# A change to a kernel

A Trainium2 kernel in raw Bass. Each change is traced through the code before it is run; then its result is given, and at the end why.

## The inputs

From the reference program:

~~~python
kernel_name = 'mk_early_fusion_d1_tok_img512_r4_7e329e'
~~~

The reference program's inputs, by name, type and shape:

~~~text
x: float32 [8, 1, 128, 128]
txt: float32 [8, 128, 128]
L0_tok_W1_w: float32 [128, 256]
L0_tok_W1_b: float32 [128]
L0_tok_W1_sw: float32 [128, 256]
L0_tok_W1_sb: float32 [128]
L0_tok_W2_w: float32 [128, 256]
L0_tok_W2_b: float32 [128]
L0_tok_W2_sw: float32 [128, 256]
L0_tok_W2_sb: float32 [128]
L0_tok_W3_w: float32 [128, 128]
L0_tok_W3_b: float32 [128]
L0_tok_eps_in1: float32 [256]
L0_tok_eps_out1: float32 [128]
L0_tok_eps_in2: float32 [256]
L0_tok_eps_out2: float32 [128]
L0_attn_Wq: float32 [128, 256]
L0_attn_bq: float32 [256]
L0_attn_Wk: float32 [128, 256]
L0_attn_bk: float32 [256]
L0_attn_Wv: float32 [128, 128]
L0_attn_bv: float32 [128]
L0_ffn_gate_w: float32 [8, 128]
L0_ffn_w1: float32 [8, 512, 128]
L0_ffn_w2: float32 [8, 128, 512]
L0_ffn_w3: float32 [8, 512, 128]
L0_ffn_sw1: float32 [512, 128]
L0_ffn_sw2: float32 [128, 512]
~~~

## The kernel

This version passes the check below. Parts that the changes do not touch are left out, as marked.

~~~python
import math
import numpy as np
import concourse.bass as bass
from concourse import mybir
from contextlib import ExitStack
B, IMG_SIDE, PATCH = 8, 128, 16
SIDE = IMG_SIDE // PATCH
N_IMG, N_TXT = SIDE * SIDE, 128
SEQ = N_IMG + N_TXT
D = 128
T = B * SEQ // 128
PAIRS = B // 2
TJ = 3
PT = TJ * 128
HEADS, DH = 8, 16
HS = 2 * HEADS
HSC = 8
LAM = 0.5
KC = PATCH * PATCH // 128
E, I = 8, 512
IC = I // 128
SLOT_TILES = (B * SEQ + E * 127) // 128
EPS = 1e-5
NPART = 3
K_PARTS = (0, 1, 2, 0, 1, 0)
Q_PARTS = (0, 0, 0, 1, 1, 2)
SROWS = 16 * len(K_PARTS)
SHALF = SEQ - 128
# ... lines 29 to 40 left out
def build_kernel(nc, xT, txt, wn, npack, rows, wpack, cpack, w13, w2, out):
# ... lines 42 to 47 left out
    split_dram = nc.dram_tensor("split_scratch", [4 * PAIRS, NPART, 128, PT], BF16, kind="Internal").ap()
# ... lines 49 to 51 left out
    with ctx:
        def sb(name, shape, dt=F32):
            return ctx.enter_context(nc.sbuf_tensor(name, shape, dt))
        def sem(name):
            return ctx.enter_context(nc.semaphore(name))
        bank = [ctx.enter_context(nc.psum_tensor(f"bank{i}", [128, 512], F32)) for i in range(8)]
        NST = 3
# ... lines 59 to 74 left out
        def C(name):
            return c_sb[:, CC[name]]
        def N(name):
            return np_sb[:, NC_[name]]
        ident = C("ident")
# ... lines 80 to 86 left out
        bq4 = sb("bq4", [128, 2])
# ... lines 88 to 102 left out
        NF = 4
        f_ring = sb("f_ring", [128, NF, PT])
        r1, r1v = sb("r1", [128, PT]), sb("r1v", [128, PT])
        parts = sb("parts", [128, NF, NPART, PT], BF16)
# ... lines 107 to 115 stand in the diff
        rs = sb("rs", [128, TJ, HS])
        o1 = sb("o1", [128, TJ, HS, DH])
        o2 = sb("o2", [128, TJ * D])
        lg = sb("lg", [128, T, E])
        mxl = sb("mxl", [128, T])
        oh = sb("oh", [128, T, E])
# ... lines 122 to 127 stand in the diff
        incl = sb("incl", [128, E])
        base = sb("base", [128, E])
        one8 = sb("one8", [128, E])
# ... lines 131 to 136 left out
        spaces = {"stack": [words, 0], "exp": [p_ring[:, :, :, :, :].rearrange("p a g s q -> p (a g s q)"), 0]}
# ... lines 138 to 146 left out
        xs = carve("exp", NX, XW)
        xsT = carve("exp", 2, D)
# ... lines 149 to 156 left out
        ld_x, ld_wn, ld_rows, ld_wp, ld_c, ld_txt, ld_np = [sem(f"ld_{n}") for n in ("x", "wn", "rows", "wp", "c", "txt", "np")]
        ld_exp = sem("ld_exp")
        dve_step, pool_step, act_step = sem("dve_step"), sem("pool_step"), sem("act_step")
        noise_done, diag_done, eo_mm = sem("noise_done"), sem("diag_done"), sem("eo_mm")
        noisy = sem("noisy")
        tok_mm = sem("tok_mm")
        gm_done = sem("gm_done")
        ex_done = sem("ex_done")
        act_done = sem("act_done")
        h_mm = sem("h_mm")
        hn_ready = sem("hn_ready")
        tr_done = sem("tr_done")
        hnT_done = sem("hnT_done")
        bq_done = sem("bq_done")
        misc_ready = sem("misc_ready")
        out_read = sem("out_read")
        f_done = sem("f_done")
        hi_done = sem("hi_done")
        split_done = [sem(f"split_done{i}") for i in range(NF)]
        split_wr = [sem(f"split_wr{i}") for i in range(NF)]
        stack_ld = [[sem(f"stack_ld{i}{c}") for c in range(2)] for i in range(NST)]
        max_ld = [[sem(f"max_ld{i}{c}") for c in range(2)] for i in range(NST)]
        init_done = sem("init_done")
# ... lines 180 to 186 stand in the diff
        zero_done, xs_zeroed, scattered = sem("zero_done"), sem("xs_zeroed"), sem("scattered")
        sh_mm, sh_act, sh_y, sh_add = [sem(n) for n in ("sh_mm", "sh_act", "sh_y", "sh_add")]
        xs_ld = [sem(f"xs_ld{i}") for i in range(NX)]
        x_tr, x_cp, up_a, up_b, silu_done, gated, g_tr, g_cp, y_mm, y_cp = [sem(n) for n in (
            "x_tr", "x_cp", "up_a", "up_b", "silu_done", "gated", "g_tr", "g_cp", "y_mm", "y_cp")]
# ... lines 192 to 205 stand in the diff
        UP_BANKS, GT_BANK, XT_BANK, Y_BANKS, RANK_BANK = ((2, 3), (6, 7)), 1, 4, (5, 0), 4
        def mbank(item):
            return bank[6 + misc_no[item] % 2]
        def evacuated(item):
            kind, p, n = item
            if kind == "proj":
                return (f_done, 4 * p + n + 1) if n < 4 else (v_done, p + 1)
            return (mx_evac, 2 * p + n + 1) if kind == "max" else (out_read, TJ * p + n + 1)
        def batches(j):
            return {0: [(0, 128, 0)], 1: [(0, SHALF, 0), (SHALF, 128 - SHALF, 1)], 2: [(0, 128, 1)]}[j]
        block = ctx.enter_context(nc.Block())
        @block.sync
        def _(sp):
            sp.dma_start(np_sb[:, :], npack).then_inc(ld_np, 16)
            sp.dma_start(c_sb[:, :], cpack).then_inc(ld_c, 16)
            sp.dma_start(wn_sb, wn).then_inc(ld_wn, 16)
            sp.dma_start(x_sb, xT).then_inc(ld_x, 16)
            sp.dma_start(rows_sb[:, :, :], rows.to_broadcast([128, 2, 128])).then_inc(ld_rows, 16)
            sp.dma_start(wp_sb[:, :], wpack).then_inc(ld_wp, 16)
            for b in range(B):
                p, odd = divmod(b, 2)
                if odd:
                    sp.dma_start(h[:, TJ * p + 2, :], txt[b, :, :]).then_inc(ld_txt, 16)
                else:
                    sp.dma_start(h[N_IMG:128, TJ * p, :], txt[b, 0:128 - N_IMG, :]).then_inc(ld_txt, 16)
                    sp.dma_start(h[0:SHALF, TJ * p + 1, :], txt[b, 128 - N_IMG:128, :]).then_inc(ld_txt, 16)
            def store_parts(r):
# ... lines 233 to 274 stand in the diff
                sp.dma_start(w13_sb[:, e, :, :], w13[e, :, :, :]).then_inc(ld_exp, 16)
                sp.dma_start(w2_sb[:, e, :, :], w2[e, :, :, :]).then_inc(ld_exp, 16)
            def load_xs(t):
                if t >= NX:
                    sp.wait_ge(x_tr, t - NX + 1)
                    sp.wait_ge(id_done, t - NX + 1)
                sp.dma_start(xs[:, t % NX, :], xs_dram[128 * t:128 * (t + 1), :]).then_inc(xs_ld[t % NX], 16)
            base_v = base_dram.rearrange("(t p) d -> p t d", p=128)
            for tc in range(2):
                sp.wait_ge(sh_add, tc + 1)
                sp.dma_start(base_v[:, 4 * tc:4 * tc + 4, :], h[:, 4 * tc:4 * tc + 4, :]).then_inc(base_st, 16)
            sp.wait_ge(scattered, 16 * T)
            for t in range(NX):
                load_xs(t)
            sp.wait_ge(sh_add, 3)
            sp.dma_start(base_v[:, 8:12, :], h[:, 8:12, :]).then_inc(base_st, 16)
# ... lines 291 to 293 left out
        def _(pool):
            steps = [0]
            def link(ins):
                steps[0] += 1
                ins.then_inc(pool_step, 1)
                pool.wait_ge(pool_step, steps[0])
# ... lines 300 to 302 left out
            def ones_rows(b):
                if b == NST - 1:
                    pool.wait_ge(h_mm, 2)
                pool.memset(k_st[b][SROWS:SROWS + NPART, :, :], 1.0).then_inc(ones_done, 1)
                pool.wait_ge(ones_done, b + 1)
            def split(r):
                pool.wait_ge(f_done, r + 1)
                pool.wait_ge(hi_done, r + 1)
                f, pr = f_ring[:, r % NF, :], parts[:, r % NF, :, :]
                link(pool.tensor_tensor(r1[:, :], f, pr[:, 0, :], ALU.subtract))
# ... lines 313 to 339 stand in the diff
                pool.indirect_dma_start(out=xs_dram, out_offset=bass.IndirectOffsetOnAxis(ap=slot_u[:, t:t + 1], axis=0),
                                        in_=hn[:, t, :], in_offset=None).then_inc(scattered, 16)
            def index(t):
                return bass.IndirectOffsetOnAxis(ap=id_u[:, t:t + 1], axis=0)
            def gather_base(t):
# ... lines 345 to 350 left out
                pool.indirect_dma_start(out=y_base[:, t % NY, :], out_offset=None, in_=base_dram, in_offset=index(t),
                                        bounds_check=B * SEQ - 1, oob_is_err=False).then_inc(based[t % NY], 16)
            gather_base(0)
            gather_base(1)
            for t in range(SLOT_TILES):
                pool.wait_ge(y_cp, t + 1)
                pool.indirect_dma_start(out=out, out_offset=index(t), in_=y_sb[:, t % NY, :], in_offset=None,
                                        bounds_check=B * SEQ - 1, oob_is_err=False).then_inc(stored[t % NY], 16)
# ... lines 359 to 363 left out
        def _(act):
            for half in range(2):
                act.wait_ge(gm_done, half + 1)
                c = slice(HALF_TOK * half, HALF_TOK * (half + 1))
                act.activation(ex[:, c], gm[:, c], ACT.Exp).then_inc(ex_done, 1)
            def copy_hnT(n):
# ... lines 370 to 414 stand in the diff
            evac_max(0, 1)
# ... lines 416 to 435 stand in the diff
            copy_hnT(PAIRS + 2)
            def gelu(k):
                act.wait_ge(sh_mm, k + 1)
# ... lines 439 to 441 left out
                act.activation(a_sh[:, tc % 2, ic, :], bank[SH_BANKS[k % 4]][:, :], ACT.Gelu).then_inc(sh_act, 1)
            for k in range(4):
                gelu(k)
            copy_hnT(PAIRS + 3)
            for k in range(4, 3 * IC):
                gelu(k)
            def silu(t):
# ... lines 449 to 451 left out
                act.activation(sA[:, t % 2, :], bank[UP_BANKS[0][t % 2]][:, :], ACT.Silu).then_inc(silu_done, 1)
            def copy_gT(t):
# ... lines 454 to 456 left out
                act.activation(gT[:, t % 2, :], bank[GT_BANK][:, :], ACT.Copy).then_inc(g_cp, 1)
# ... lines 458 to 463 left out
        def _(dve):
            steps = [0]
            def link(ins):
                steps[0] += 1
                ins.then_inc(dve_step, 1)
                dve.wait_ge(dve_step, steps[0])
# ... lines 470 to 482 left out
            dve.wait_ge(ld_c, 16)
            for m in range(2):
                dve.tensor_scalar(diag[:, m, :], ident, noise[:, 4 + m:5 + m], None, ALU.mult).then_inc(diag_done, 1)
            dve.wait_ge(ld_wn, 16)
            dve.wait_ge(eo_mm, 1)
            for m, wdst in enumerate((w1n, w2n)):
# ... lines 489 to 492 left out
                dve.tensor_tensor(wdst[:, :, :], wt[:, :, :], wn_sb[:, 2 * m, :, :], ALU.add).then_inc(noisy, 1)
# ... lines 494 to 497 left out
            dve.tensor_scalar(bq4[:, :], N("bq"), DH ** -0.5, None, ALU.mult).then_inc(bq_done, 1)
# ... lines 499 to 502 left out
            for half in range(2):
                c = slice(HALF_TOK * half, HALF_TOK * (half + 1))
                dve.wait_ge(tok_mm, 2 * half + 1)
                dve.tensor_scalar(gm[:, c], bank[3 * half][:, 0:HALF_TOK], bn_[:, 0:1], 20.0, ALU.add, ALU.min).then_inc(gm_done, 1)
            def mish(half):
# ... lines 508 to 513 left out
                link(dve.tensor_scalar(mr[:, c], mu[:, c], 2.0, None, ALU.add))
                link(dve.reciprocal(ex[:, c], mr[:, c]))
                link(dve.tensor_tensor(mu[:, c], mu[:, c], ex[:, c], ALU.mult))
                dve.tensor_tensor(g_sb[:, c], mu[:, c], inner[:, c], ALU.mult).then_inc(act_done, 1)
            hv = h[:, :, :].rearrange("p (a j) d -> p a j d", j=TJ)
            def image_tokens(half):
                dve.wait_ge(h_mm, half + 1)
                n = PAIRS // 2
                for odd in range(2):
                    q = slice(64 * odd, 64 * odd + 64)
                    pb = peb[q, :].rearrange("p (a d) -> p a d", a=1).to_broadcast([64, n, D])
                    link(dve.tensor_tensor(hv[q, n * half:n * (half + 1), odd, :], bank[2 + 3 * half][q, 0:n * D].rearrange("p (a d) -> p a d", a=n), pb, ALU.add))
# ... lines 526 to 532 left out
            def ln_scale(t0, t1):
                link(dve.tensor_scalar(ve[:, t0:t1], mv[:, t0:t1, 1], EPS, None, ALU.add))
                rsqrt(rstd[:, t0:t1], ve[:, t0:t1], ln_u[:, t0:t1])
# ... lines 536 to 578 stand in the diff
                o2v = o2[:, :].rearrange("p (a x) -> p a x", a=2 * TJ)
                link(dve.tensor_tensor(o2v, ov[:, :, 0, :], ov[:, :, 1, :], ALU.add))
                link(dve.tensor_tensor(hp, hp, o2v, ALU.add))
                ln_stats(TJ * p, TJ * (p + 1))
            mish(0)
            image_tokens(0)
            dve.wait_ge(ld_txt, 16 * 3 * PAIRS)
# ... lines 586 to 617 stand in the diff
            link(dve.tensor_reduce(mxl[:, :], lg[:, :, :], AX.X, ALU.max))
            def wide(ap):
                return ap.rearrange("p (t a) -> p t a", a=1).to_broadcast([128, T, E])
            def over_tiles(ap):
                return ap.rearrange("p (a e) -> p a e", a=1).to_broadcast([128, T, E])
            link(dve.tensor_tensor(oh[:, :, :], lg[:, :, :], wide(mxl[:, :]), ALU.is_ge))
            link(dve.tensor_tensor(oh[:, :, :], oh[:, :, :], over_tiles(C("prio")), ALU.mult))
# ... lines 625 to 628 left out
            link(dve.tensor_reduce(cnt[:, :], bank[RANK_BANK][:, 256:256 + T * E].rearrange("p (t e) -> p e t", e=E), AX.X, ALU.add))
            link(dve.tensor_scalar(cnt[:, :], cnt[:, :], 127.0, None, ALU.add))
# ... lines 631 to 633 left out
            link(dve.tensor_tensor_scan(incl[:, :], one8[:, :], tiles_e[:, :], 0.0, ALU.mult, ALU.add))
            link(dve.tensor_tensor(base[:, :], incl[:, :], tiles_e[:, :], ALU.subtract))
            link(dve.tensor_scalar(base[:, :], base[:, :], 128.0, None, ALU.mult))
            link(dve.tensor_tensor(lg[:, :, :], bank[RANK_BANK][:, 128:128 + T * E].rearrange("p (t e) -> p t e", e=E), over_tiles(base[:, :]), ALU.add))
            link(dve.tensor_tensor(lg[:, :, :], lg[:, :, :], oh[:, :, :], ALU.mult))
            link(dve.tensor_reduce(slot_f[:, :], lg[:, :, :], AX.X, ALU.add))
# ... lines 640 to 646 left out
            for tc in range(3):
                dve.wait_ge(sh_y, tc + 1)
                hv4 = h[:, 4 * tc:4 * tc + 4, :].rearrange("p t d -> p (t d)")
                dve.tensor_tensor(hv4, bank[SY_BANKS[tc]][:, :], hv4, ALU.add).then_inc(sh_add, 1)
            def take_x(t):
# ... lines 652 to 656 left out
                dve.tensor_copy(xsT[:, t % 2, :], bank[XT_BANK][:, 0:D]).then_inc(x_cp, 1)
            def gate(t):
# ... lines 659 to 662 left out
                dve.tensor_tensor(gate_sb[:, t % 2, :], bank[UP_BANKS[1][t % 2]][:, :], sA[:, t % 2, :], ALU.mult).then_inc(gated, 1)
            def add_base(t):
# ... lines 665 to 668 left out
                dve.tensor_tensor(y_sb[:, t % NY, :], bank[Y_BANKS[t % 2]][:, 0:D], y_base[:, t % NY, :], ALU.add).then_inc(y_cp, 1)
# ... lines 670 to 678 left out
        def _(pe):
            pe.wait_ge(ld_c, 16)
# ... lines 681 to 685 left out
            for half in range(2):
                for m, wsrc in enumerate((w1n, w2n)):
                    pe.wait_ge(noisy, m + 1)
                    for kc in range(KC):
                        ins = pe.matmul(bank[3 * half + m][:, 0:HALF_TOK], wsrc[:, kc, :], x_sb[:, kc, HALF_TOK * half:HALF_TOK * (half + 1)],
                                        start=(kc == 0), stop=(kc == KC - 1))
                    ins.then_inc(tok_mm, 1)
            def image_tokens(half):
                pe.wait_ge(act_done, half + 1)
                pe.wait_ge(ld_wp, 16)
                for b in range(B // 2):
                    p, odd = divmod(b, 2)
                    at = HALF_TOK * half + N_IMG * b
                    ins = pe.matmul(bank[2 + 3 * half][64 * odd:64 * odd + 64, D * p:D * (p + 1)], g_sb[:, at:at + N_IMG], W("w3"), start=True, stop=True)
                ins.then_inc(h_mm, 1)
            def transposes(n):
                pe.wait_ge(hn_ready, TJ * (n + 1))
                if n >= 2:
                    pe.wait_ge(hnT_done, n - 1)
                if n >= PAIRS and n < PAIRS + 2:
                    pe.wait_ge(s_max, TJ * HEADS * PAIRS)
                for i in range(TJ):
                    ins = pe.transpose(bank[n % 2][:, 128 * i:128 * (i + 1)], hn[:, TJ * (n % PAIRS) + i, 0:D], ident)
                ins.then_inc(tr_done, 1)
            image_tokens(0)
            def wait_bank(item):
# ... lines 712 to 727 stand in the diff
            def score(p, hd, j):
                g = TJ * (HEADS * p + hd) + j
# ... lines 730 to 736 stand in the diff
                    for r0, rn, bb in batches(j):
                        ins = pe.matmul(bank[g % 2][r0:r0 + rn, SEQ * s:SEQ * (s + 1)],
                                        q_st[p % NST][0:SROWS, 2 * hd + s, 128 * j + r0:128 * j + r0 + rn],
                                        k_st[p % NST][0:SROWS, 2 * hd + s, SEQ * bb:SEQ * (bb + 1)], start=True, stop=True)
# ... lines 741 to 757 stand in the diff
                    for r0, rn, bb in batches(j):
                        ins = pe.matmul(bank[2 + g % 2][r0:r0 + rn, SEQ * s:SEQ * (s + 1)],
# ... lines 760 to 792 stand in the diff
            for g in range(TJ * HEADS):
                if g == GH + 3:
                    max_rows(0, 0)
                score(0, g // TJ, g % TJ)
            max_rows(0, 1)
            for p in range(PAIRS):
                nxt = [(p + 1, a // TJ, a % TJ) for a in range(TJ * HEADS)] if p + 1 < PAIRS else []
                for hd in range(HEADS):
                    half = 2 * p + hd // 4
                    ahead = nxt[4 * hd:4 * hd + 4]
                    for j in range(TJ):
# ... lines 804 to 826 stand in the diff
                    ins = pe.matmul(bank[RANK_BANK][:, E * t:E * (t + 1)], hnT[:, 128 * t:128 * (t + 1)], W("gate"), start=True, stop=True)
                if t1 == T:
                    ins.then_inc(lg_mm, 1)
            def sh_hidden(k):
                tc, ic = divmod(k, IC)
                pe.wait_ge(hnT_done, PAIRS + (4 * tc + 3) // TJ + 1)
                if k >= 4:
                    pe.wait_ge(sh_act, k - 3)
                elif k < 2:
                    pe.wait_ge(exp_done, TJ * HEADS * PAIRS)
                else:
                    pe.wait_ge(out_read, TJ * PAIRS)
                pe.matmul(bank[SH_BANKS[k % 4]][:, :], W("sw1")[:, 128 * ic:128 * (ic + 1)], hnT[:, 512 * tc:512 * (tc + 1)], start=True, stop=True)\
                    .then_inc(sh_mm, 1)
            def sh_out(tc):
                pe.wait_ge(sh_act, IC * (tc + 1))
                if tc == 0:
                    pe.wait_ge(av_free[1], 2 * PAIRS)
                if tc >= 2:
                    pe.wait_ge(sh_add, tc - 1)
                for i in range(4):
                    for ic in range(IC):
# ... lines 849 to 864 stand in the diff
            pe.matmul(rank, tri_b[:, :], ohv, start=True, stop=False)
# ... lines 866 to 872 stand in the diff
            def turn_x(t):
                pe.wait_ge(xs_ld[t % NX], 16 * (t // NX + 1))
                if t >= 1:
# ... lines 876 to 878 left out
                pe.transpose(bank[XT_BANK][:, 0:D], xs[:, t % NX, 0:D], ident).then_inc(x_tr, 1)
            def up(t, e, m):
# ... lines 881 to 885 left out
                pe.matmul(bank[UP_BANKS[m][t % 2]][:, :], xsT[:, t % 2, :], w13_sb[:, bass.ds(e, 1), m, :].rearrange("p a i -> p (a i)"), start=True, stop=True)\
                    .then_inc(up_b if m else up_a, 1)
            def turn_g(t):
# ... lines 889 to 891 left out
                for c in range(IC):
                    ins = pe.transpose(bank[GT_BANK][:, 128 * c:128 * (c + 1)], gate_sb[:, t % 2, 128 * c:128 * (c + 1)], ident)
# ... lines 894 to 911 left out
            for t in range(SLOT_TILES):
# ... lines 913 to 916 left out
                nxt = expert_of(t + 1) if t + 1 < SLOT_TILES else None
# ... lines 918 to 965 left out
~~~

## The check

Each version is built for the chip and then run in the instruction-level simulator with its race detector on. The run must end, and the outputs must be finite and agree with the reference within bounds. A version can fail by a data race, a semaphore race, a deadlock, NaN or inf, wrong values, a read of memory that it has not written, or a refusal by the build. The simulator fills memory that was never written with NaN and refuses most reads of bytes that still belong to an earlier tile.

## Change 1, to the kernel above

~~~diff
--- before.py
+++ after.py
@@ -107,9 +107,9 @@
         q_st, k_st = [[stacks[:, (2 * i + m) * 2 * SF:(2 * i + m + 1) * 2 * SF].rearrange("p (g t) -> p g t", g=HS) for i in range(NST)] for m in range(2)]
         vaug = sb("vaug", [128, T, HEADS, 32])
         smax = sb("smax", [128, 2, TJ, HS])
-        mx_f = sb("mx_f", [HSC, PT])
-        mx_r = sb("mx_r", [HSC, PT])
-        mx_p = sb("mx_p", [HSC, 2, NPART, PT], BF16)
+        mx_r = sb("mx_r", [128, TJ, HSC])
+        mx_s = sb("mx_s", [128, 2, TJ, NPART, HSC], BF16)
+        mx_p = sb("mx_p", [NPART * HSC, 2, PT], BF16)
         GH = TJ * HEADS // 2
         p_ring = sb("p_ring", [128, 2, GH, 2, SEQ])
         oT = sb("oT", [128, 2, 2, PT])
@@ -122,6 +122,7 @@
         oh_b = sb("oh_b", [128, T, E], BF16)
         tri_b = sb("tri_b", [128, 128], BF16)
         ones_b = sb("ones_b", [128, 128], BF16)
+        ident_b = sb("ident_b", [128, 128], BF16)
         cnt = sb("cnt", [128, E])
         cnt_i = sb("cnt_i", [128, E], I32)
         tiles_e = sb("tiles_e", [128, E])
@@ -180,7 +181,7 @@
         ones_done = sem("ones_done")
         v_done = sem("v_done")
         s_ready, s_max = sem("s_ready"), sem("s_max")
-        mx_evac, mx_hi, mx_split = sem("mx_evac"), sem("mx_hi"), sem("mx_split")
+        mx_evac, mx_split = sem("mx_evac"), sem("mx_split")
         st_ready, exp_done = sem("st_ready"), sem("exp_done")
         av_done, av_free = sem("av_done"), [sem("av_free0"), sem("av_free1")]
         lg_mm, oh_done, rank_mm, slot_done, et_done = [sem(n) for n in ("lg_mm", "oh_done", "rank_mm", "slot_done", "et_done")]
@@ -192,14 +193,16 @@
         id_done, base_clear, base_st = sem("id_done"), sem("base_clear"), sem("base_st")
         based = [sem(f"based{i}") for i in range(NY)]
         stored = [sem(f"stored{i}") for i in range(NY)]
+        INIT = 6
         def proj_items(p):
             return [("proj", p, n) for n in range(5)]
         misc_order = proj_items(0) + proj_items(1) + [("max", 0, 0), ("max", 0, 1)]
         for p in range(PAIRS):
             misc_order += proj_items(p + 2) if p + 2 < PAIRS else []
             misc_order += [("max", p + 1, 0)] if p + 1 < PAIRS else []
-            misc_order += [("out", p - 1, j) for j in range(TJ)] if p >= 1 else []
+            misc_order += [("out", p - 1, 0)] if p >= 1 else []
             misc_order += [("max", p + 1, 1)] if p + 1 < PAIRS else []
+            misc_order += [("out", p - 1, j) for j in range(1, TJ)] if p >= 1 else []
         misc_order += [("out", PAIRS - 1, j) for j in range(TJ)]
         misc_no = {item: n for n, item in enumerate(misc_order)}
         SH_BANKS, SY_BANKS = (2, 3, 6, 7), (5, 0, 5)
@@ -233,42 +236,41 @@
                 sp.wait_ge(split_done[r % NF], r // NF + 1)
                 sp.dma_start(split_dram[r, :, :, :].rearrange("s x t -> x s t"), parts[:, r % NF, :, :])\
                     .then_inc(split_wr[r % NF], 16)
-            def load_stacks(p):
+            def load_stacks(p, ch):
                 b = p % NST
                 if p >= NST:
                     sp.wait_ge(st_ready, TJ * HEADS * (p - NST + 1))
-                for n in range(4):
-                    r, ch = 4 * p + n, n // 2
-                    if n % 2 == 0:
-                        st, blocks = q_st[b], [(j, 1, s) for j, s in enumerate(Q_PARTS)]
-                    else:
-                        st, blocks = k_st[b], [(0, 3, 0), (3, 2, 0), (5, 1, 0)]
+                for m, st, blocks in ((0, q_st[b], ((0, 3, 0, 1), (3, 2, 1, 1), (5, 1, 2, 1))), (1, k_st[b], ((0, 1, 0, 3), (3, 1, 0, 2), (5, 1, 0, 1)))):
+                    r = 4 * p + 2 * ch + m
                     sp.wait_ge(split_wr[r % NF], 16 * (r // NF + 1))
-                    src = split_dram[r, :, :, :].rearrange("s (d g) t -> (s d) (g t)", g=HSC)
-                    for j, m, s in blocks:
-                        sp.dma_start(st[16 * j:16 * (j + m), HSC * ch:HSC * (ch + 1), :].rearrange("p g t -> p (g t)"),
-                                     src[16 * s:16 * (s + m), :]).then_inc(stack_ld[b][ch], 16)
+                    src = split_dram[r, :, :, :].rearrange("s (d g) t -> s d (g t)", g=HSC)
+                    for j, copies, s, n in blocks:
+                        dst = st[16 * j:16 * (j + copies * n), HSC * ch:HSC * (ch + 1), :].rearrange("p g t -> p (g t)")
+                        part = src[s:s + 1, :, :].to_broadcast([copies, 16, HSC * PT]) if m == 0 else \
+                            src[s:s + n, :, :].rearrange("s d x -> (s d) x")
+                        sp.dma_start(dst, part).then_inc(stack_ld[b][ch], 16)
             def load_max(p, ch):
                 b = p % NST
-                sp.wait_ge(mx_split, 2 * p + ch + 1)
+                sp.wait_ge(mx_evac, 2 * p + ch + 1)
                 for s in range(NPART):
-                    sp.dma_start(q_st[b][SROWS + s:SROWS + s + 1, HSC * ch:HSC * (ch + 1), :], mx_p[:, ch, s, :])\
+                    sp.dma_start(q_st[b][SROWS + s:SROWS + s + 1, HSC * ch:HSC * (ch + 1), :], mx_p[HSC * s:HSC * (s + 1), ch, :])\
                         .then_inc(max_ld[b][ch], 16)
-            for p in range(2):
-                for n in range(4):
+            def send(p, ch):
+                for n in (2 * ch, 2 * ch + 1):
                     store_parts(4 * p + n)
-                load_stacks(p)
+                load_stacks(p, ch)
             for ch in range(2):
+                send(0, ch)
+            for ch in range(2):
+                send(1, ch)
                 load_max(0, ch)
             sp.wait_ge(zero_done, 1)
             for t in range(SLOT_TILES):
                 sp.dma_start(xs_dram[128 * t:128 * (t + 1), :], empty[:, :]).then_inc(xs_zeroed, 16)
             for p in range(1, PAIRS):
-                if p + 1 < PAIRS:
-                    for n in range(4):
-                        store_parts(4 * (p + 1) + n)
-                    load_stacks(p + 1)
                 for ch in range(2):
+                    if p + 1 < PAIRS:
+                        send(p + 1, ch)
                     load_max(p, ch)
             sp.wait_ge(st_ready, TJ * HEADS * (PAIRS - 1))
             for e in range(E):
@@ -313,27 +315,21 @@
                 link(pool.tensor_scalar(pr[:, 1, :], r1[:, :], 1.0, 0.0, ALU.mult, ALU.add))
                 pool.tensor_tensor(pr[:, 2, :], r1[:, :], pr[:, 1, :], ALU.subtract).then_inc(split_done[r % NF], 1)
                 pool.wait_ge(split_done[r % NF], r // NF + 1)
-            def split_max(p, ch):
-                pool.wait_ge(mx_evac, 2 * p + ch + 1)
-                pool.wait_ge(mx_hi, 2 * p + ch + 1)
-                mp = mx_p[:, ch, :, :]
-                link(pool.tensor_tensor(mx_r[:, :], mx_f[:, :], mp[:, 0, :], ALU.subtract))
-                link(pool.tensor_scalar(mp[:, 1, :], mx_r[:, :], 1.0, 0.0, ALU.mult, ALU.add))
-                pool.tensor_tensor(mp[:, 2, :], mx_r[:, :], mp[:, 1, :], ALU.subtract).then_inc(mx_split, 1)
-                pool.wait_ge(mx_split, 2 * p + ch + 1)
             ones_rows(0)
             ones_rows(1)
-            for r in (0, 2, 4, 5, 6, 7):
+            pool.memset(vaug[:, :, :, DH:DH + 1], 1.0).then_inc(init_done, 1)
+            pool.memset(vaug[:, :, :, DH + 1:32], 0.0).then_inc(init_done, 1)
+            pool.memset(one8[:, :], 1.0).then_inc(init_done, 1)
+            pool.wait_ge(ld_c, 16)
+            for dst, name in ((ident_b, "ident"), (tri_b, "tri"), (ones_b, "ones")):
+                pool.tensor_copy(dst[:, :], C(name)).then_inc(init_done, 1)
+            pool.wait_ge(init_done, INIT)
+            for r in range(16):
+                if r in (1, 3):
+                    continue
                 split(r)
-            ones_rows(2)
-            for ch in range(2):
-                split_max(0, ch)
-            for p in range(1, PAIRS):
-                if p + 1 < PAIRS:
-                    for n in range(4):
-                        split(4 * (p + 1) + n)
-                for ch in range(2):
-                    split_max(p, ch)
+                if r == 7:
+                    ones_rows(2)
             pool.wait_ge(slot_done, 1)
             pool.wait_ge(xs_zeroed, 16 * SLOT_TILES)
             for t in range(T):
@@ -370,45 +366,43 @@
                 act.wait_ge(tr_done, n + 1)
                 c = PT * (n % PAIRS)
                 act.activation(hnT[:, c:c + PT], bank[n % 2][:, 0:PT], ACT.Copy).then_inc(hnT_done, 1)
-            def evac_proj(p):
-                for n in range(4):
-                    r = 4 * p + n
-                    item = ("proj", p, n)
-                    act.wait_ge(misc_ready, misc_no[item] + 1)
-                    if r >= NF:
-                        act.wait_ge(split_done[r % NF], r // NF)
-                    bias = N("bk")[:, n // 2:n // 2 + 1] if n % 2 else bq4[:, n // 2:n // 2 + 1]
-                    act.activation(f_ring[:, r % NF, :], mbank(item)[:, 0:PT], ACT.Identity, bias=bias,
-                                   scale=1.0 if n % 2 else DH ** -0.5).then_inc(f_done, 1)
+            def evac_proj(p, n):
+                r = 4 * p + n
+                item = ("proj", p, n)
+                act.wait_ge(misc_ready, misc_no[item] + 1)
+                if r >= NF:
+                    act.wait_ge(split_done[r % NF], r // NF)
+                    act.wait_ge(split_wr[r % NF], 16 * (r // NF))
+                bias = N("bk")[:, n // 2:n // 2 + 1] if n % 2 else bq4[:, n // 2:n // 2 + 1]
+                for dst, done in ((parts[:, r % NF, 0, :], hi_done), (f_ring[:, r % NF, :], f_done)):
+                    act.activation(dst, mbank(item)[:, 0:PT], ACT.Identity, bias=bias, scale=1.0 if n % 2 else DH ** -0.5).then_inc(done, 1)
             def evac_max(p, ch):
                 item = ("max", p, ch)
                 act.wait_ge(misc_ready, misc_no[item] + 1)
                 if p >= 1:
                     act.wait_ge(max_ld[(p - 1) % NST][ch], 16 * NPART * ((p - 1) // NST + 1))
-                if p + ch >= 1:
-                    act.wait_ge(mx_split, 2 * p + ch)
-                act.activation(mx_f[:, :], mbank(item)[0:HSC, 0:PT], ACT.Copy).then_inc(mx_evac, 1)
-                act.wait_ge(mx_evac, 2 * p + ch + 1)
-                act.activation(mx_p[:, ch, 0, :], mx_f[:, :], ACT.Copy).then_inc(mx_hi, 1)
+                act.activation(mx_p[:, ch, :], mbank(item)[0:NPART * HSC, 0:PT], ACT.Copy).then_inc(mx_evac, 1)
             def exp(p, hd, j):
                 g = TJ * (HEADS * p + hd) + j
                 act.wait_ge(st_ready, g + 1)
                 half = g // GH
                 if half >= 2:
-                    act.wait_ge(av_done, 4 * (half - 1))
+                    act.wait_ge(av_done, 8 * (half - 1))
                 act.activation(p_ring[:, half % 2, g % GH, :, :], bank[2 + g % 2][:, 0:2 * SEQ].rearrange("p (s q) -> p s q", s=2),
                                ACT.Exp).then_inc(exp_done, 1)
             def evac_av(half, bb):
-                act.wait_ge(av_done, 4 * half + 2 * (bb + 1))
+                act.wait_ge(av_done, 8 * half + 4 * (bb + 1))
                 if half >= 2 and half % 2 == 0 and bb == 0:
                     act.wait_ge(misc_ready, misc_no[("out", half // 2 - 1, TJ - 1)] + 1)
                 act.activation(oT[:, half % 2, :, SEQ * bb:SEQ * (bb + 1)],
                                bank[4 + bb][:, 0:2 * SEQ].rearrange("p (s q) -> p s q", s=2), ACT.Copy).then_inc(av_free[bb], 1)
             copy_hnT(0)
             act.wait_ge(bq_done, 1)
-            evac_proj(0)
+            for n in range(4):
+                evac_proj(0, n)
             copy_hnT(1)
-            evac_proj(1)
+            for n in range(4):
+                evac_proj(1, n)
             copy_hnT(2)
             copy_hnT(3)
             evac_max(0, 0)
@@ -416,20 +410,21 @@
             for p in range(PAIRS):
                 for hd in range(HEADS):
                     half = 2 * p + hd // 4
-                    for j in range(TJ):
-                        exp(p, hd, j)
+                    exp(p, hd, 0)
+                    if hd in (1, 2) and p + 2 < PAIRS:
+                        evac_proj(p + 2, 2 * hd - 1)
+                    exp(p, hd, 1)
+                    exp(p, hd, 2)
+                    if hd in (0, 1) and p + 2 < PAIRS:
+                        evac_proj(p + 2, 2 * hd)
                     if hd % 4 == 0 and half >= 2:
                         evac_av(half - 2, 1)
                     if hd % 4 == 2 and half >= 1:
                         evac_av(half - 1, 0)
-                    if hd == 2 and p + 2 < PAIRS:
-                        evac_proj(p + 2)
-                    if hd == 3 and p + 1 < PAIRS:
-                        evac_max(p + 1, 0)
-                    if hd == 6 and p + 1 < PAIRS:
-                        evac_max(p + 1, 1)
-                    if hd in (5, 6) and p == PAIRS - 1:
-                        copy_hnT(PAIRS + hd - 5)
+                    if hd in (3, 6) and p + 1 < PAIRS:
+                        evac_max(p + 1, hd // 6)
+                    if hd in (2, 3) and p == PAIRS - 1:
+                        copy_hnT(PAIRS + hd - 2)
             evac_av(2 * PAIRS - 2, 1)
             evac_av(2 * PAIRS - 1, 0)
             evac_av(2 * PAIRS - 1, 1)
@@ -536,43 +531,48 @@
                 for t in range(t0, t1):
                     dve.tensor_scalar(hn[:, t, 0:D], h[:, t, :], mv[:, t, 0:1], rstd[:, t:t + 1], ALU.subtract, ALU.mult)\
                         .then_inc(hn_ready, 1)
-            def high_part(p):
-                for n in range(4):
-                    r = 4 * p + n
-                    f, pr = f_ring[:, r % NF, :], parts[:, r % NF, :, :]
-                    dve.wait_ge(f_done, r + 1)
-                    if r >= NF:
-                        dve.wait_ge(split_wr[r % NF], 16 * (r // NF))
-                    dve.tensor_copy(pr[:, 0, :], f).then_inc(hi_done, 1)
-                    if r in (1, 3):
-                        dve.wait_ge(hi_done, r + 1)
-                        link(dve.tensor_tensor(r1v[:, :], f, pr[:, 0, :], ALU.subtract))
-                        link(dve.tensor_copy(pr[:, 1, :], r1v[:, :]))
-                        dve.tensor_tensor(pr[:, 2, :], r1v[:, :], pr[:, 1, :], ALU.subtract).then_inc(split_done[r % NF], 1)
+            def split(r):
+                f, pr = f_ring[:, r % NF, :], parts[:, r % NF, :, :]
+                dve.wait_ge(hi_done, r + 1)
+                dve.wait_ge(f_done, r + 1)
+                link(dve.tensor_tensor(r1v[:, :], f, pr[:, 0, :], ALU.subtract))
+                link(dve.tensor_copy(pr[:, 1, :], r1v[:, :]))
+                dve.tensor_tensor(pr[:, 2, :], r1v[:, :], pr[:, 1, :], ALU.subtract).then_inc(split_done[r % NF], 1)
+                dve.wait_ge(split_done[r % NF], 1)
+            def take_v(p):
                 item = ("proj", p, 4)
                 dve.wait_ge(misc_ready, misc_no[item] + 1)
                 bv = rows_sb[:, 1:2, :].rearrange("p a (h d) -> p a h d", d=DH).to_broadcast([128, TJ, HEADS, DH])
-                for j in range(TJ):
-                    ins = dve.tensor_tensor(vaug[:, TJ * p + j, :, 0:DH], mbank(item)[:, 128 * j:128 * (j + 1)].rearrange("p (h d) -> p h d", d=DH),
-                                            bv[:, j, :, :], ALU.add)
-                ins.then_inc(v_done, 1)
+                dve.tensor_tensor(vaug[:, TJ * p:TJ * (p + 1), :, 0:DH], mbank(item)[:, 0:PT].rearrange("p (j h d) -> p j h d", j=TJ, d=DH),
+                                  bv, ALU.add).then_inc(v_done, 1)
             def row_max(p, hd, j):
                 g = TJ * (HEADS * p + hd) + j
                 dve.wait_ge(s_ready, g + 1)
                 if p >= 2 and g % (TJ * HEADS) == 0:
-                    dve.wait_ge(misc_ready, misc_no[("max", p - 2, 1)] + 1)
+                    dve.wait_ge(mx_split, 2 * (p - 1))
                 dve.tensor_reduce(smax[:, p % 2, j, 2 * hd:2 * hd + 2], bank[g % 2][:, 0:2 * SEQ].rearrange("p (s k) -> p s k", s=2),
                                   AX.X, ALU.max, negate=True).then_inc(s_max, 1)
-            def attn_out(p):
-                for j in range(TJ):
-                    item = ("out", p, j)
-                    dve.wait_ge(misc_ready, misc_no[item] + 1)
-                    v = mbank(item)[:, :].rearrange("p (a c) -> p a c", c=32)
-                    link(dve.reciprocal(rs[:, j, :], v[:, :, DH]))
-                    rv = rs[:, j, :].rearrange("p (a s b) -> p a s b", s=2, b=4)
-                    link(dve.tensor_scalar(rv[:, :, 1, :], rv[:, :, 1, :], -LAM, None, ALU.mult))
-                    dve.tensor_tensor(o1[:, j, :, :], v[:, :, 0:DH], rs[:, j, :].rearrange("p (a c) -> p a c", c=1).to_broadcast([128, HS, DH]), ALU.mult)\
-                        .then_inc(out_read, 1)
+            def split_max(p, ch):
+                dve.wait_ge(s_max, TJ * HEADS * p + GH * (ch + 1))
+                if p >= 1:
+                    dve.wait_ge(misc_ready, misc_no[("max", p - 1, ch)] + 1)
+                if p + ch >= 1:
+                    dve.wait_ge(mx_split, 2 * p + ch)
+                src = smax[:, p % 2, :, HSC * ch:HSC * (ch + 1)]
+                link(dve.tensor_copy(mx_s[:, ch, :, 0, :], src))
+                link(dve.tensor_tensor(mx_r[:, :, :], src, mx_s[:, ch, :, 0, :], ALU.subtract))
+                link(dve.tensor_copy(mx_s[:, ch, :, 1, :], mx_r[:, :, :]))
+                dve.tensor_tensor(mx_s[:, ch, :, 2, :], mx_r[:, :, :], mx_s[:, ch, :, 1, :], ALU.subtract).then_inc(mx_split, 1)
+            def out_tile(p, j):
+                item = ("out", p, j)
+                dve.wait_ge(misc_ready, misc_no[item] + 1)
+                v = mbank(item)[:, :].rearrange("p (a c) -> p a c", c=32)
+                link(dve.reciprocal(rs[:, j, :], v[:, :, DH]))
+                rv = rs[:, j, :].rearrange("p (a s b) -> p a s b", s=2, b=4)
+                link(dve.tensor_scalar(rv[:, :, 1, :], rv[:, :, 1, :], -LAM, None, ALU.mult))
+                dve.tensor_tensor(o1[:, j, :, :], v[:, :, 0:DH], rs[:, j, :].rearrange("p (a c) -> p a c", c=1).to_broadcast([128, HS, DH]), ALU.mult)\
+                    .then_inc(out_read, 1)
+            def out_join(p):
                 dve.wait_ge(out_read, TJ * (p + 1))
                 ov = o1[:, :, :, :].rearrange("p j (a s b) d -> p (j a) s (b d)", s=2, b=4)
                 hp = h[:, TJ * p:TJ * (p + 1), :].rearrange("p j (a x) -> p (j a) x", a=2)
@@ -586,32 +586,36 @@
             ln_stats(0, 6)
             ln_scale(0, 6)
             mish(1)
-            high_part(0)
+            split(1)
+            split(3)
+            take_v(0)
             image_tokens(1)
             ln_stats(6, 12)
             ln_scale(6, 12)
-            high_part(1)
-            dve.tensor_copy(tri_b[:, :], C("tri"))
-            dve.tensor_copy(ones_b[:, :], C("ones"))
-            dve.memset(one8[:, :], 1.0)
-            dve.memset(vaug[:, :, :, DH:DH + 1], 1.0)
-            dve.memset(vaug[:, :, :, DH + 1:32], 0.0).then_inc(init_done, 1)
-            for hd in range(HEADS):
-                for j in range(TJ):
-                    row_max(0, hd, j)
+            take_v(1)
+            for a in range(TJ * HEADS):
+                row_max(0, a // TJ, a % TJ)
+                if (a + 1) % GH == 0:
+                    split_max(0, a // GH)
             for p in range(PAIRS):
                 nxt = [(p + 1, a // TJ, a % TJ) for a in range(TJ * HEADS)] if p + 1 < PAIRS else []
                 for hd in range(HEADS):
                     for g in nxt[4 * hd:4 * hd + 4]:
                         row_max(*g)
+                    if hd in (2, 5) and nxt:
+                        split_max(p + 1, hd // 5)
                     if hd == 2 and p + 2 < PAIRS:
-                        high_part(p + 2)
-                    if hd == 5 and p == PAIRS - 1:
+                        take_v(p + 2)
+                    if hd == 0 and p == PAIRS - 1:
                         ln_scale(0, 6)
-                    if hd == 5 and p >= 1:
-                        attn_out(p - 1)
+                    if hd >= 5 and p >= 1:
+                        out_tile(p - 1, hd - 5)
+                if p >= 1:
+                    out_join(p - 1)
             ln_scale(6, 9)
-            attn_out(PAIRS - 1)
+            for j in range(TJ):
+                out_tile(PAIRS - 1, j)
+            out_join(PAIRS - 1)
             ln_scale(9, 12)
             dve.wait_ge(lg_mm, 1)
             link(dve.tensor_copy(lg[:, :, :], bank[RANK_BANK][:, 0:T * E].rearrange("p (t e) -> p t e", e=E)))
@@ -712,16 +716,15 @@
                 n = misc_no[item]
                 if n >= 2:
                     pe.wait_ge(*evacuated(misc_order[n - 2]))
-            def proj(p):
+            def proj(p, n):
                 tok = slice(PT * p, PT * (p + 1))
                 pe.wait_ge(hnT_done, p + 1)
-                for n in range(4):
-                    item = ("proj", p, n)
-                    wait_bank(item)
+                item = ("proj", p, n)
+                wait_bank(item)
+                if n < 4:
                     w = W("wk" if n % 2 else "wq")[:, 128 * (n // 2):128 * (n // 2) + 128]
                     pe.matmul(mbank(item)[:, 0:PT], w, hnT[:, tok], start=True, stop=True).then_inc(misc_ready, 1)
-                item = ("proj", p, 4)
-                wait_bank(item)
+                    return
                 for j in range(TJ):
                     ins = pe.matmul(mbank(item)[:, 128 * j:128 * (j + 1)], hnT[:, PT * p + 128 * j:PT * p + 128 * (j + 1)], W("wv"), start=True, stop=True)
                 ins.then_inc(misc_ready, 1)
@@ -730,7 +733,7 @@
                 if g == 0:
                     pe.wait_ge(hnT_done, PAIRS)
                 if g % GH == 0:
-                    pe.wait_ge(stack_ld[p % NST][hd // 4], 16 * 9 * (p // NST + 1))
+                    pe.wait_ge(stack_ld[p % NST][hd // 4], 16 * 6 * (p // NST + 1))
                 if g >= 2:
                     pe.wait_ge(s_max, g - 1)
                 for s in range(2):
@@ -741,17 +744,18 @@
                 ins.then_inc(s_ready, 1)
             def max_rows(p, ch):
                 item = ("max", p, ch)
-                pe.wait_ge(s_max, TJ * HEADS * p + GH * (ch + 1))
+                pe.wait_ge(init_done, INIT)
+                pe.wait_ge(mx_split, 2 * p + ch + 1)
                 wait_bank(item)
                 for j in range(TJ):
-                    ins = pe.transpose(mbank(item)[0:HSC, 128 * j:128 * (j + 1)], smax[:, p % 2, j, HSC * ch:HSC * (ch + 1)], ident)
+                    ins = pe.matmul(mbank(item)[0:NPART * HSC, 128 * j:128 * (j + 1)], mx_s[:, ch, j, :, :].rearrange("p s g -> p (s g)"), ident_b[:, :],
+                                    start=True, stop=True)
                 ins.then_inc(misc_ready, 1)
             def score_t(p, hd, j):
                 g = TJ * (HEADS * p + hd) + j
                 if g % GH == 0:
                     pe.wait_ge(max_ld[p % NST][hd // 4], 16 * NPART * (p // NST + 1))
                     pe.wait_ge(ones_done, NST)
-                    pe.wait_ge(init_done, 1)
                 if g >= 2:
                     pe.wait_ge(exp_done, g - 1)
                 for s in range(2):
@@ -760,33 +764,35 @@
                                         k_st[p % NST][0:SROWS + NPART, 2 * hd + s, 128 * j + r0:128 * j + r0 + rn],
                                         q_st[p % NST][0:SROWS + NPART, 2 * hd + s, SEQ * bb:SEQ * (bb + 1)], start=True, stop=True)
                 ins.then_inc(st_ready, 1)
-            def weigh(half, c):
-                bb, j, r0, rn = ((0, 0, 0, 128), (0, 1, 0, SHALF), (1, 1, SHALF, 128 - SHALF), (1, 2, 0, 128))[c]
+            def weigh(half, u):
+                bb, s, i = u // 4, u // 2 % 2, u % 2
+                j, r0, rn = (((0, 0, 128), (1, 0, SHALF)), ((1, SHALF, 128 - SHALF), (2, 0, 128)))[bb][i]
                 p, hg = divmod(half, 2)
-                if c == 0:
+                if u == 0:
                     pe.wait_ge(exp_done, GH * (half + 1))
-                if c % 2 == 0 and half >= 1:
+                    pe.wait_ge(v_done, p + 1)
+                if u % 4 == 0 and half >= 1:
                     pe.wait_ge(av_free[bb], half)
                 for a in range(4):
-                    ins = pe.matmul(bank[4 + bb][32 * a:32 * a + 32, 0:2 * SEQ], vaug[r0:r0 + rn, TJ * p + j, 4 * hg + a, :],
-                                    p_ring[r0:r0 + rn, half % 2, TJ * a + j, :, :].rearrange("p s q -> p (s q)"),
-                                    start=(c % 2 == 0), stop=(c % 2 == 1))
+                    ins = pe.matmul(bank[4 + bb][32 * a:32 * a + 32, SEQ * s:SEQ * (s + 1)], vaug[r0:r0 + rn, TJ * p + j, 4 * hg + a, :],
+                                    p_ring[r0:r0 + rn, half % 2, TJ * a + j, s, :], start=(i == 0), stop=(i == 1))
                 ins.then_inc(av_done, 1)
-            def out_rows(p):
+            def out_rows(p, j):
                 for bb in range(2):
                     pe.wait_ge(av_free[bb], 2 * (p + 1))
-                for j in range(TJ):
-                    item = ("out", p, j)
-                    wait_bank(item)
-                    for hg in range(2):
-                        for s in range(2):
-                            c = 128 * (2 * hg + s)
-                            ins = pe.transpose(mbank(item)[:, c:c + 128], oT[:, hg, s, 128 * j:128 * (j + 1)], ident)
-                    ins.then_inc(misc_ready, 1)
+                item = ("out", p, j)
+                wait_bank(item)
+                for hg in range(2):
+                    for s in range(2):
+                        c = 128 * (2 * hg + s)
+                        ins = pe.transpose(mbank(item)[:, c:c + 128], oT[:, hg, s, 128 * j:128 * (j + 1)], ident)
+                ins.then_inc(misc_ready, 1)
             transposes(0)
-            proj(0)
+            for n in range(5):
+                proj(0, n)
             transposes(1)
-            proj(1)
+            for n in range(5):
+                proj(1, n)
             image_tokens(1)
             transposes(2)
             transposes(3)
@@ -804,23 +810,25 @@
                         if ahead:
                             score(*ahead[j])
                         score_t(p, hd, j)
+                        if j == 1:
+                            if hd < 3 and p + 2 < PAIRS:
+                                proj(p + 2, 2 * hd)
+                            if hd in (3, 6) and nxt:
+                                max_rows(p + 1, hd // 6)
+                            if hd == 7 and p >= 1:
+                                out_rows(p - 1, 2)
+                            if hd in (1, 2) and p == PAIRS - 1:
+                                transposes(PAIRS + hd - 1)
+                        elif half >= 1:
+                            weigh(half - 1, 2 * (hd % 4) + j // 2)
                     if ahead:
                         score(*ahead[3])
-                    if half >= 1:
-                        weigh(half - 1, hd % 4)
-                    if hd == 2 and p + 2 < PAIRS:
-                        proj(p + 2)
-                    if hd == 3 and nxt:
-                        max_rows(p + 1, 0)
-                    if hd == 5 and p >= 1:
-                        out_rows(p - 1)
-                    if hd == 6 and nxt:
-                        max_rows(p + 1, 1)
-                    if hd in (5, 6) and p == PAIRS - 1:
-                        transposes(PAIRS + hd - 5)
-            for c in range(4):
-                weigh(2 * PAIRS - 1, c)
-            transposes(PAIRS + 2)
+                    if hd < 2 and p + 2 < PAIRS:
+                        proj(p + 2, 2 * hd + 1)
+                    if hd in (5, 6) and p >= 1:
+                        out_rows(p - 1, hd - 5)
+            for u in range(8):
+                weigh(2 * PAIRS - 1, u)
             def logits(t0, t1):
                 pe.wait_ge(hnT_done, PAIRS + (t1 - 1) // TJ + 1)
                 for t in range(t0, t1):
@@ -849,16 +857,16 @@
                         ins = pe.matmul(bank[SY_BANKS[tc]][:, 128 * i:128 * (i + 1)], a_sh[:, tc % 2, ic, 128 * i:128 * (i + 1)],
                                         W("sw2")[:, D * ic:D * (ic + 1)], start=(ic == 0), stop=(ic == IC - 1))
                 ins.then_inc(sh_y, 1)
-            sh_hidden(0)
-            sh_hidden(1)
-            pe.wait_ge(av_free[0], 2 * PAIRS)
+            for j in range(TJ):
+                out_rows(PAIRS - 1, j)
+            transposes(PAIRS + 2)
             logits(0, 9)
-            out_rows(PAIRS - 1)
-            for k in range(2, 8):
+            for k in range(4):
                 sh_hidden(k)
             transposes(PAIRS + 3)
             logits(9, T)
-            sh_out(0)
+            sh_hidden(4)
+            sh_hidden(5)
             pe.wait_ge(oh_done, 1)
             rank = bank[RANK_BANK][:, 128:128 + T * E]
             ohv = oh_b[:, :, :].rearrange("p t e -> p (t e)")
@@ -866,7 +874,8 @@
             for u in range(1, T):
                 pe.matmul(rank[:, E * u:T * E], ones_b[:, :], ohv[:, 0:E * (T - u)], start=False, stop=(u == T - 1))
             pe.matmul(bank[RANK_BANK][:, 256:256 + T * E], ones_b[:, :], ohv, start=True, stop=True).then_inc(rank_mm, 1)
-            for k in range(8, 12):
+            sh_out(0)
+            for k in range(6, 12):
                 sh_hidden(k)
             sh_out(1)
             sh_out(2)
~~~

### Trace

1. The diff, in order.
 - `mx_f` goes; `mx_r` and `mx_p` get new shapes, and `mx_s` and `ident_b` are new.
 - `mx_hi` goes and `INIT = 6` arrives. In `misc_order`, ("out", p-1, 0) now stands before ("max", p+1, 1), and the other two out tiles stand after it.
 - SP: `load_stacks(p, ch)` issues six DMAs, some with a broadcast source. `load_max` waits on `mx_evac`. `send` interleaves stores and loads.
 - Pool: memsets and casts carry `init_done`; `split_max` leaves; splits run over r.
 - ACT: `evac_proj(p, n)` writes both `parts` and `f_ring`; `evac_max` is one copy; the `av_done` factor becomes 8; the calls are re-spread.
 - DVE: `split`, `take_v`, `split_max`, `out_tile` and `out_join` replace the larger functions.
 - PE: `proj(p, n)`, `max_rows` by matmul, `weigh` in eight units, `out_rows(p, j)`, and a new tail order.

2. Stack loads. For q, blocks (0,3,0,1), (3,2,1,1), (5,1,2,1) give parts 0,0,0,1,1,2, which is `Q_PARTS`. For k, parts 0,1,2 then 0,1 then 0 give `K_PARTS`. The step from s to s+1 is 128·PT, 16 times the d step of 8·PT, so `(s d)` merges. Each (p, ch) issues 3+3 DMAs, and `score` waits for `16 * 6 * (p // NST + 1)`. The broadcast source [3,16,3072] holds the same 48·3072 elements as its destination. The counts agree.

3. Initialisation. Do six increments reach `init_done`? Two memsets of `vaug`, one of `one8` and three casts make 6. PE waits for `INIT` in `max_rows(0, 0)`, before any `weigh`. DVE writes only `vaug[..., 0:DH]`, disjoint from columns 16 to 31. DVE reads `one8` after `lg_mm`, which PE raises after that wait. Closed.

4. Projection split. ACT writes `parts[:, r % NF, 0, :]` after `split_done` ≥ r//NF and `split_wr` ≥ 16·(r//NF). For r=4 these are 1 and 16; for r=11, 2 and 32; for r=15, 3 and 48. The splitters wait for both `hi_done` and `f_done`. PE reuses the bank on `f_done`, raised by the second of two reads on ACT, whose queue the Trainium skill calls strict FIFO. DVE handles r=1 and 3, and slot 1 passes to Pool only after ACT saw its first count. Closed.

5. Row maxima. `mx_s[:, ch, j]` is [128, 24] bf16 and `ident_b` is [128,128] bf16, giving 24 fp32 PSUM rows. Row 8s+g lands in `mx_p[8s+g]`, and `load_max` takes rows 8s to 8s+7. DVE reuses `mx_s` after `misc_ready` passes max(p-1, ch), and `smax` after `mx_split` reaches 2(p-1). `evac_max` waits for the earlier `max_ld`. The data path closes.

6. Weighing. Units run (bb, s, i) with start at i=0 and stop at i=1, so each 192-column group ends before the next clears bits in its quadrant. The PSUM page of the Trainium skill says `first_mm` clears bits and leaves data, so the s=0 result survives. Per half, 8 increments match `8 * (half - 1)` in `exp` and `8 * half + 4 * (bb + 1)` in `evac_av`. PE issues u=2·(hd%4) and the next at j=0 and j=2. Closed.

7. Misc ring, first trip p=0. Items 12 to 16 are proj(2, 0..4), 17 is max(1,0), 18 is max(1,1). PE issues proj(2,2) after score_t g=4. Its bank wait is `f_done` 9, which ACT meets after exp g=2. proj(2,3) needs 10, met after exp g=3. proj(2,4) needs 11, met after exp g=5. max(1,1) needs `v_done` 3, met by `take_v(2)`. No cycle in this trip.

8. Middle trip p=1. Items 19 to 23 are proj(3, 0..4), 24 is max(2,0), 25 is out(0,0), 26 is max(2,1), 27 is out(0,1), 28 is out(0,2). PE issues 25 at the end of hd=5, 26 at hd=6 j=1, 27 at the end of hd=6, and 28 at hd=7 j=1. Issue order matches the numbering. Item 28 waits for item 26: `evacuated` gives (`mx_evac`, 2·2+1+1 = 6).

9. Does ACT reach that sixth `mx_evac`? At p=1, hd=6, half is 3. After the three exps the code tests `if hd % 4 == 2 and half >= 1: evac_av(half - 1, 0)`, which calls `evac_av(2, 0)`. Only afterwards comes `if hd in (3, 6) and p + 1 < PAIRS: evac_max(p + 1, hd // 6)`, the call that makes count 6. Earlier evacuations are (0,0), (0,1), (1,0), (1,1), (2,0): five.

10. What does `evac_av(2, 0)` wait for? With half=2 and bb=0 it executes `act.wait_ge(misc_ready, misc_no[("out", half // 2 - 1, TJ - 1)] + 1)`, that is out(0,2), value 29. This guards `oT[:, 0]` until pair 0 is transposed. The `misc_ready` value of 29 comes only from PE's `out_rows(0, 2)`, which first calls `wait_bank(item)` for `mx_evac` ≥ 6.

11. Can PE get around it? It reaches hd=7 j=1: score_t g=46 needs `exp_done` 45, and ACT finished 45 exps by the end of hd=6. PE then stops at `mx_evac` 6. ACT stands at `misc_ready` 29, with at most 28 available. Each needs the other's later instruction, whatever the timing. Before the change, all three out tiles of pair 0 preceded max(2,1) and were issued at hd=5, so that wait pointed to earlier work.

12. Remaining places, briefly. SP's `load_max(2, 1)` waits for the same missing `mx_evac` 6, which adds another blocked engine. The tail issues out(3, j) after both final `av_free` counts are due, but execution does not reach it. The new PSUM and SBUF operands show no illegal engine access.

13. Weighing. The layouts, part tables and semaphore totals agree. The cycle between ACT's `evac_av(2, 0)` and PE's `out_rows(0, 2)` is certain on every schedule and arises in pair 1, before any output is written. The forecast is a hang, with ACT on `misc_ready` and PE on `mx_evac`.

Verdict before the run: it deadlocks (chance of passing: 3 in 100).

### Result

The version deadlocked.

~~~text
DeadlockException: Deadlock detected!
simulate(): machine quiescent with 45 timeline(s) still parked — deadlock:
  core 0 I-1615: parked on SemWait { wait: SyncWait { sync_type: semaphore, id: 124, ant_name: Some("misc_ready"), wait_mode: sem_ge_imm, wait_value: Some(29), wait_reg: None }, receive_overhead_ns: 7 }
  core 0 I-209: parked on SemWait { wait: SyncWait { sync_type: semaphore, id: 153, ant_name: Some("mx_evac"), wait_mode: sem_ge_imm, wait_value: Some(6), wait_reg: None }, receive_overhead_ns: 0 }
  core 0 I-2889: parked on SemWait { wait: SyncWait { sync_type: semaphore, id: 153, ant_name: Some("mx_evac"), wait_mode: sem_ge_imm, wait_value: Some(6), wait_reg: None }, receive_overhead_ns: 29 }
[cut]
~~~

## Trying a fix

Steps 9 to 11 found this fault. `misc_ready` 29 is ACT's guard in `evac_av(2, 0)`; the two `mx_evac` 6 waits fit PE's `out_rows(0, 2)` and SP's `load_max(2, 1)`. The list is cut. ACT must evacuate max(2,1) before that guard.

~~~diff
--- before.py
+++ after.py
@@ -420,8 +420,8 @@
                     if hd % 4 == 0 and half >= 2:
                         evac_av(half - 2, 1)
+                    if hd in (3, 6) and p + 1 < PAIRS:
+                        evac_max(p + 1, hd // 6)
                     if hd % 4 == 2 and half >= 1:
                         evac_av(half - 1, 0)
-                    if hd in (3, 6) and p + 1 < PAIRS:
-                        evac_max(p + 1, hd // 6)
                     if hd in (2, 3) and p == PAIRS - 1:
                         copy_hnT(PAIRS + hd - 2)
~~~

`evac_max(2, 1)` needs `misc_ready` 27, issued by PE at hd=6, j=1, with 43 exps enough for its scores. Count 6 then frees out(0,2), whose 29 frees `evac_av(2, 0)`. Pair 2 closes likewise with `mx_evac` 8 and `misc_ready` 34; pair 3 has no max item. No count or buffer changes. The remaining risk is a race or fault in the later pairs or the reordered tail, which the hang hid. Chance of passing: 85 in 100.

The patched version passed the check.

The run confirms that the swap cures the fault; it was not run on a chip. The change stays whole, but `evac_av(half - 1, 0)` now queues behind the max item's wait at hd=6. One detail is corrected. "`misc_ready` 29 is ACT's guard" is not certain for the parked line: DVE's `out_tile(0, 2)` waits for 29 too. No other printed place needs mending.

## Why change 1 failed

A wait must not need work that can start only after a later instruction of the waiting engine's own in-order stream. The code's semaphore order gives this rule; the Trainium skill calls ScalarE's queue strict FIFO and lists unsatisfiable waits as a cause of hangs. A chip would therefore hang too (not run). The old kernel was protected because all three out tiles stood before ("max", p+1, 1) and were issued at hd=5.

The trace in hindsight. The forecast was right, and by the real cause. Steps 8 to 11 decided it, and they hold. Step 12 foresaw SP's block on the same count, which fits one of the two parks on 6. The first run settles that the version hangs, and the pass of the patched version, which only swaps two blocks on ACT, bears out the cycle. The closures in steps 2 to 6 on data and races are supported by that pass in the simulator, which says nothing of a chip.

To carry over. When a change splits or reorders items in a shared bank ring, renumber them and recheck every wait on a ring count in another engine's in-order stream: the producer's own bank wait must not need an instruction that stands later in that same stream.
